# A change to a kernel

A Trainium2 kernel in raw Bass. Each change is traced through the code before it is run; then its result is given, and at the end why.

## The kernel

This version passes the check below.

~~~python
import concourse.bass as bass
from concourse import mybir
from contextlib import ExitStack
B = 512
D = 128
N_TABLES = 26
F = N_TABLES + 1
P = 128
TILES = B // P
SLOTS = 32
COLS = 28
PAIR_COLS = (F + 1) // 2
CHUNKS = (PAIR_COLS + 3) // 4
H1, H2 = 512, 256
PART = 125
ONEHOT = [5, 9, 21, 22, 2, 3, 4]
GATHERED = [f for f in range(N_TABLES) if f not in ONEHOT]
FEATURE_OF_SLOT = [0] + [f + 1 for f in ONEHOT] + [f + 1 for f in GATHERED]
SLOT_ONEHOT = 1
SLOT_GATHERED = 1 + len(ONEHOT)
GROUP = 4
GROUPS = [list(range(g, min(g + GROUP, len(GATHERED)))) for g in range(0, len(GATHERED), GROUP)]
BIAS_ROW = 64
ON_DVE = []
ROWS_AFTER = [[(0, 1), (1, 3), (3, 5), (5, 5)], [(0, 1), (1, 2), (2, 3), (3, 5)], [(0, 1), (1, 1), (1, 2), (2, 3)]]
RING = 5
MADE_FIRST = 4
RING_ACT = 4
def by_act(rows, c):
    return c == rows - 1 or rows > 8 and c == rows // 2
LAST = TILES - 1
BATCH = 32
BATCHES = [(t, s) for t in range(TILES) for s in range(0, P, BATCH)]
PARTS_POOL = [(0, 64), (64, 96)]
PIECES = [(t, 0, H1) for t in range(LAST)] + [(LAST, 0, H1 // 2), (LAST, H1 // 2, H1)]
def order():
    n, groups = len(ONEHOT), len(GROUPS)
    def rows(t, first, end=groups):
        return [x for g in range(first, min(end, groups)) for x in (("rows", t, g), ("out", "rows", t, g))]
    steps = [("make", 0, 0), ("split", 0), ("make", 0, 1), ("out", "dense")]
    for i in range(n):
        steps += [("onehot", i)]
        if i + 1 < n:
            steps += [("split", i + 1), ("make", i + 1, 0), ("make", i + 1, 1)]
        else:
            steps += [("weights", 0)]
        steps += [("out", "onehot", i)]
        if i >= 1:
            steps += rows(0, i - 1, i)
    steps += rows(0, n - 1)
    def pairs(b):
        return [("gram", b), ("pairs", b)]
    for t in range(LAST):
        for q in range(4):
            steps += pairs(4 * t + q)
            if t == 0:
                steps += [*rows(t + 1, *ROWS_AFTER[t][q]), ("weights", q + 1)]
            elif q == 0:
                steps += rows(t + 1, *ROWS_AFTER[t][q])
            elif q == 1:
                steps += [("one", t - 1), *rows(t + 1, *ROWS_AFTER[t][q])]
            elif q == 2:
                steps += [("hidden", t - 1), ("out", "hidden", t - 1), *rows(t + 1, *ROWS_AFTER[t][q])]
            else:
                steps += [("bias", t - 1), ("two", t - 1), *rows(t + 1, *ROWS_AFTER[t][q])]
        steps += [("parts", t)]
    t, b = LAST - 1, 4 * LAST
    return steps + [*rows(LAST, 3, 4), ("one", t), *rows(LAST, 4), ("hidden", t), ("out", "hidden", t),
                    *pairs(b), *pairs(b + 1), *pairs(b + 2), *pairs(b + 3), ("parts", LAST), ("bias", t), ("two", t),
                    ("one", LAST), ("one", LAST + 1), ("hidden", LAST), ("out", "hidden", LAST), ("bias", LAST),
                    ("hidden", LAST + 1), ("out", "hidden", LAST + 1), ("two", LAST)]
def tower(nc, dense, ids, ids_by_table, tables, w1_pairs, w1_dense, b1, w2, b2, w3, identity, row_ids,
          pair_mask, out):
    fp32, f32r, i32 = mybir.dt.float32, mybir.dt.float32r, mybir.dt.int32
    ALU, ACT = mybir.AluOpType, mybir.ActivationFunctionType
    n_onehot = len(ONEHOT)
    rows_per_part = [tables[f].shape[0] // PART for f in ONEHOT]
    max_rows = max(rows_per_part)
    with ExitStack() as ctx:
        def sb(name, shape, dt=fp32):
            return ctx.enter_context(nc.sbuf_tensor(name, shape, dt))
        def sem(name):
            return ctx.enter_context(nc.semaphore(name))
        index = sb("index", [P, TILES, N_TABLES], i32)
        onehot_ids = [sb(f"onehot_ids{i}", [P, B], i32) for i in range(3)]
        ident = sb("ident", [P, P])
        row_id = sb("row_id", [P, 4, max_rows])
        mask = sb("mask", [P, CHUNKS], i32)
        dense_rows = sb("dense_rows", [P, TILES, D])
        rows = sb("rows", [P, 2, len(GATHERED), D])
        XT = sb("XT", [P, TILES, P, SLOTS])
        tables_raw = sb("tables_raw", [P, 2 * max_rows * D])
        table = [tables_raw[:, i * max_rows * D:(i + 1) * max_rows * D].rearrange("p (r d) -> p r d", d=D)
                 for i in range(2)]
        table_hi = [sb(f"table_hi{i}", [P, max_rows, D], f32r) for i in range(2)]
        table_lo = [sb(f"table_lo{i}", [P, max_rows, D], f32r) for i in range(2)]
        onehot_dve = [sb(f"onehot_dve{i}", [P, B], f32r) for i in range(RING)]
        onehot_act = [sb(f"onehot_act{i}", [P, B], f32r) for i in range(RING_ACT)]
        distance = sb("distance", [P, B])
        Z = sb("Z", [P, CHUNKS, 2, P])
        w1_raw = tables_raw[:, 0:CHUNKS * H1].rearrange("p (c n) -> p c n", n=H1)
        w1d = sb("w1d", [P, 2, H1])
        w2s = sb("w2s", [P, H1 // P, H2])
        Zp = [sb(f"Z_{x}", [P, 2, CHUNKS, P], f32r) for x in "hl"]
        denseT = [sb(f"denseT_{x}", [P, TILES, P], f32r) for x in "hl"]
        w1p = [sb(f"w1p_{x}", [P, CHUNKS, H1], f32r) for x in "hl"]
        w1s = [sb(f"w1s_{x}", [P, H1], f32r) for x in "hl"]
        ones = sb("ones", [1, P])
        h1 = sb("h1", [P, 2, H1])
        h1T = sb("h1T", [P, H1 // P, P])
        b2s = sb("b2s", [1, H2])
        w3s = sb("w3s", [P, H2])
        h2w = sb("h2w", [P, H2])
        y = sb("y", [P, TILES])
        gram = ctx.enter_context(nc.psum_tensor("gram", [P, 4, 512], fp32))
        featT = ctx.enter_context(nc.psum_tensor("featT", [P, 2, 512], fp32))
        ps1 = [ctx.enter_context(nc.psum_tensor("ps1", [P, H1], fp32))[:, :]] * LAST
        ps1 += [gram[:, half, 0:H1 // 2] for half in range(2)]
        ps2 = ctx.enter_context(nc.psum_tensor("ps2", [P, 512], fp32))[:, 0:H2]
        index_loaded = sem("index_loaded")
        row_id_loaded = sem("row_id_loaded")
        ident_loaded = sem("ident_loaded")
        mask_loaded = sem("mask_loaded")
        ids_loaded = [sem(f"ids_loaded{i}") for i in range(3)]
        dense_loaded = sem("dense_loaded")
        w1d_loaded = sem("w1d_loaded")
        w1_loaded = sem("w1_loaded")
        w2_loaded = sem("w2_loaded")
        table_loaded = [sem(f"table_loaded{i}") for i in range(2)]
        gathered = [[sem(f"gathered{t}_{g}") for g in range(len(GROUPS))] for t in range(TILES)]
        padded = sem("padded")
        w1_summed = sem("w1_summed")
        weights_hi = sem("weights_hi")
        weights_lo = sem("weights_lo")
        bias_row = sem("bias_row")
        hi_ready = sem("hi_ready")
        lo_ready = sem("lo_ready")
        onehot_ready = sem("onehot_ready")
        distance_ready = sem("distance_ready")
        onehot_ready_act = sem("onehot_ready_act")
        onehot_used = sem("onehot_used")
        featT_ready = sem("featT_ready")
        featT_act = sem("featT_act")
        featT_dve = sem("featT_dve")
        dense_hi = sem("dense_hi")
        dense_lo = sem("dense_lo")
        gram_ready = sem("gram_ready")
        base_copied = sem("base_copied")
        pairs_done = sem("pairs_done")
        Zhi_ready = sem("Zhi_ready")
        Zlo_ready = sem("Zlo_ready")
        Zhi_pool = sem("Zhi_pool")
        Zlo_pool = sem("Zlo_pool")
        ps1_ready = sem("ps1_ready")
        h1_ready = sem("h1_ready")
        ps2_ready = sem("ps2_ready")
        h2_ready = sem("h2_ready")
        ones_ready = sem("ones_ready")
        y_ready = sem("y_ready")
        stored = sem("stored")
        banks = [("dense",)] + [s for s in order() if s[0] in ("rows", "hidden")]
        act_banks = [s[1:] for s in order() if s[0] == "out" and s[1:] not in ON_DVE]
        dve_banks = [s[1:] for s in order() if s[0] == "out" and s[1:] in ON_DVE]
        blocks = [(i, c) for i in range(n_onehot) for c in range(rows_per_part[i])]
        dve_blocks = [b for b in blocks if not by_act(rows_per_part[b[0]], b[1])]
        act_blocks = [b for b in blocks if by_act(rows_per_part[b[0]], b[1])]
        def written(bank):
            if bank[0] == "onehot":
                return onehot_used, sum(rows_per_part[:bank[1] + 1])
            return featT_ready, banks.index(bank) + 1
        def copied_out(bank):
            if bank in act_banks:
                return featT_act, act_banks.index(bank) + 1
            return featT_dve, dve_banks.index(bank) + 1
        def bank_to_XT(bank):
            if bank[0] == "onehot":
                src = gram[:, bank[1] % 4, :]
                return XT[:, :, :, SLOT_ONEHOT + bank[1]], src.rearrange("d (p t) -> d t p", t=TILES)
            src = featT[:, banks.index(bank) % 2, :]
            if bank[0] == "dense":
                return XT[:, :, :, 0], src.rearrange("d (t p) -> d t p", t=TILES)
            _, t, g = bank
            k = len(GROUPS[g])
            s = SLOT_GATHERED + GROUPS[g][0]
            return (XT[:, t, :, s:s + k].rearrange("d p s -> d s p"),
                    src[:, 0:k * P].rearrange("d (s p) -> d s p", s=k))
        def pair_block(batch, i, j, first, count):
            t, s0 = BATCHES[batch]
            bank = 2 * (batch % 2)
            src = gram[32 * i:32 * i + 32, bank:bank + 2, 0:4 * 4 * COLS]
            at = COLS * i + first
            src = src.rearrange("p b (q c) -> p b q c", q=4)[:, :, :, at:at + 4 * (count - 1) + 1:4]
            dst = Z[32 * j:32 * j + 32, 0:count, t % 2, s0:s0 + BATCH]
            dst = dst.rearrange("p k (b q i) -> p b q k i", b=2, q=4)[:, :, :, :, i]
            return dst, src
        def pairs_of(t):
            return 16 * sum(b[0] <= t for b in BATCHES)
        tail = slice(0, BIAS_ROW + 1)
        weights = [((w1_summed, 1), w1s[0][:, :], w1s[1][:, :], w1d[:, 0, :])]
        weights += [((w1_loaded, 16 * 3), w1p[0][:, c, :], w1p[1][:, c, :], w1_raw[:, c, :])
                    for c in range(CHUNKS - 1)]
        weights += [((w1_loaded, 16 * 3), w1p[0][tail, CHUNKS - 1, :], w1p[1][tail, CHUNKS - 1, :],
                     w1_raw[tail, CHUNKS - 1, :])]
        block = ctx.enter_context(nc.Block())
        @block.sync
        def _(sp):
            def load_table(i):
                r = rows_per_part[i]
                if i >= 3:
                    sp.wait_ge(onehot_ready, sum(b[0] <= i - 3 for b in dve_blocks))
                    sp.wait_ge(onehot_ready_act, sum(b[0] <= i - 3 for b in act_blocks))
                sp.dma_start(onehot_ids[i % 3][0:PART, :],
                             ids_by_table[i:i + 1, :].to_broadcast([PART, B])).then_inc(ids_loaded[i % 3], 16)
                if i >= 2:
                    sp.wait_ge(hi_ready, i - 1)
                    sp.wait_ge(lo_ready, i - 1)
                sp.dma_start(table[i % 2][0:PART, 0:r, :],
                             tables[ONEHOT[i]].rearrange("(p r) d -> p r d", r=r)).then_inc(table_loaded[i % 2], 16)
            sp.dma_start(index[:, :, :], ids.rearrange("(p t) f -> p t f", t=TILES)).then_inc(index_loaded, 16)
            sp.dma_start(row_id[:, :, :], row_ids).then_inc(row_id_loaded, 16)
            load_table(0)
            sp.dma_start(ident[:, :], identity).then_inc(ident_loaded, 16)
            sp.dma_start(dense_rows[:, :, :], dense.rearrange("(p t) d -> p t d", t=TILES)).then_inc(dense_loaded, 16)
            load_table(1)
            sp.dma_start(mask[:, :], pair_mask).then_inc(mask_loaded, 16)
            load_table(2)
            sp.dma_start(w1d[:, :, :], w1_dense.rearrange("(c p) n -> p c n", c=2)).then_inc(w1d_loaded, 16)
            sp.dma_start(w2s[:, :, :], w2.rearrange("(c p) n -> p c n", p=P)).then_inc(w2_loaded, 16)
            sp.dma_start(b2s[:, :], b2.unsqueeze(0)).then_inc(w2_loaded, 16)
            sp.dma_start(w3s[:, :], w3.rearrange("n o -> o n").to_broadcast([P, H2])).then_inc(w2_loaded, 16)
            for i in range(3, n_onehot):
                load_table(i)
            sp.wait_ge(hi_ready, n_onehot)
            sp.wait_ge(lo_ready, n_onehot)
            sp.dma_start(w1_raw[:, 0:CHUNKS - 1, :], w1_pairs[:, 0:CHUNKS - 1, :]).then_inc(w1_loaded, 16)
            sp.dma_start(w1_raw[0:BIAS_ROW, CHUNKS - 1, :], w1_pairs[0:BIAS_ROW, CHUNKS - 1, :]).then_inc(w1_loaded, 16)
            sp.dma_start(w1_raw[BIAS_ROW:BIAS_ROW + 1, CHUNKS - 1, :], b1.unsqueeze(0)).then_inc(w1_loaded, 16)
            sp.wait_ge(y_ready, TILES)
            sp.dma_start(out.rearrange("(p t) n -> p (t n)", t=TILES), y[:, :]).then_inc(stored, 16)
            sp.wait_ge(stored, 16)
        @block.gpsimd
        def _(pool):
            pool.wait_ge(index_loaded, 16)
            for t in range(TILES):
                for g, group in enumerate(GROUPS):
                    if t >= 2:
                        pool.wait_ge(*written(("rows", t - 2, g)))
                    for k in group:
                        f = GATHERED[k]
                        pool.indirect_dma_start(
                            rows[:, t % 2, k, :], None, tables[f],
                            bass.IndirectOffsetOnAxis(ap=index[:, t, f:f + 1], axis=0),
                        ).then_inc(gathered[t][g], 16)
            pool.wait_ge(ps1_ready, LAST - 1)
            for n, (first, end) in enumerate(PARTS_POOL):
                pool.wait_ge(pairs_done, 16 * (4 * LAST + end // BATCH))
                whole = Z[:, :, LAST % 2, first:end]
                high = Zp[0][:, LAST % 2, :, first:end]
                nc.gpsimd.tensor_copy(high, whole).then_inc(Zhi_pool, 1)
                pool.wait_ge(Zhi_pool, n + 1)
                nc.gpsimd.tensor_tensor(Zp[1][:, LAST % 2, :, first:end], whole, high.bitcast(fp32),
                                        ALU.subtract).then_inc(Zlo_pool, 1)
        @block.scalar
        def _(act):
            def copy(dst, src):
                return nc.scalar.activation(dst, src, ACT.Copy)
            for step, *a in order():
                if step == "split":
                    i, = a
                    r = rows_per_part[i]
                    act.wait_ge(table_loaded[i % 2], 16 * (i // 2 + 1))
                    if i >= 2:
                        act.wait_ge(*written(("onehot", i - 2)))
                    copy(table_hi[i % 2][0:PART, 0:r, :], table[i % 2][0:PART, 0:r, :]).then_inc(hi_ready, 1)
                elif step == "make" and a[1] == 1:
                    i = a[0]
                    act.wait_ge(row_id_loaded, 16)
                    act.wait_ge(ids_loaded[i % 3], 16 * (i // 3 + 1))
                    for n, (_, c) in enumerate(act_blocks):
                        if act_blocks[n][0] != i:
                            continue
                        if n:
                            act.wait_ge(onehot_ready_act, n)
                        nc.scalar.activation(distance[0:PART, :], onehot_ids[i % 3][0:PART, :], ACT.Abs,
                                             bias=row_id[0:PART, 2 + int(rows_per_part[i] == max_rows), c:c + 1],
                                             ).then_inc(distance_ready, 1)
                        act.wait_ge(distance_ready, n + 1)
                        if n >= RING_ACT:
                            act.wait_ge(onehot_used, blocks.index(act_blocks[n - RING_ACT]) + 1)
                        nc.scalar.activation(onehot_act[n % RING_ACT][0:PART, :], distance[0:PART, :], ACT.Relu,
                                             bias=1.0, scale=-1.0).then_inc(onehot_ready_act, 1)
                elif step == "out" and a[0] == "hidden":
                    bank = tuple(a)
                    t, first, end = PIECES[a[1]]
                    act.wait_ge(*written(bank))
                    if t >= 1:
                        act.wait_ge(ps2_ready, t)
                    src = featT[:, banks.index(bank) % 2, 0:end - first].rearrange("n (c p) -> n c p", p=P)
                    copy(h1T[:, first // P:end // P, :], src).then_inc(featT_act, 1)
                elif step == "out" and tuple(a) in act_banks:
                    act.wait_ge(*written(tuple(a)))
                    dst, src = bank_to_XT(tuple(a))
                    if a[0] == "dense":
                        copy(denseT[0][:, :, :], src).then_inc(dense_hi, 1)
                    copy(dst, src).then_inc(featT_act, 1)
                elif step == "weights":
                    piece, = a
                    act.wait_ge(*weights[piece][0])
                    _, high, _, raw = weights[piece]
                    copy(high, raw).then_inc(weights_hi, 1)
                elif step == "pairs":
                    batch, = a
                    t = BATCHES[batch][0]
                    if t >= 2:
                        act.wait_ge(Zlo_ready, 2 * (t - 1))
                    act.wait_ge(gram_ready, batch + 1)
                    for i in range(4):
                        for j in range(4):
                            count = len(range(j, PAIR_COLS, 4))
                            dst, src = pair_block(batch, i, j, PAIR_COLS - 1 + j, count)
                            copy(dst, src).then_inc(base_copied, 1)
                elif step == "one":
                    piece, = a
                    t, first, end = PIECES[piece]
                    act.wait_ge(ps1_ready, piece + 1)
                    if t >= 2:
                        act.wait_ge(*written(("hidden", t - 2)))
                    nc.scalar.activation(h1[:, t % 2, first:end], ps1[piece], ACT.Relu).then_inc(h1_ready, 1)
        @block.vector
        def _(dve):
            def low(dst, whole, high):
                return nc.vector.tensor_tensor(dst, whole, high.bitcast(fp32), ALU.subtract)
            nc.vector.memset(XT[:, :, :, F:SLOTS], 0.0).then_inc(padded, 1)
            nc.vector.memset(Z[BIAS_ROW:P, CHUNKS - 1, :, :], 1.0).then_inc(bias_row, 1)
            nc.vector.memset(ones[:, :], 1.0).then_inc(ones_ready, 1)
            dve.wait_ge(row_id_loaded, 16)
            for step, *a in order():
                if step == "split":
                    i, = a
                    r = rows_per_part[i]
                    dve.wait_ge(hi_ready, i + 1)
                    if i >= 2:
                        dve.wait_ge(*written(("onehot", i - 2)))
                    low(table_lo[i % 2][0:PART, 0:r, :], table[i % 2][0:PART, 0:r, :],
                        table_hi[i % 2][0:PART, 0:r, :]).then_inc(lo_ready, 1)
                elif step == "make":
                    i, rest = a
                    r = rows_per_part[i]
                    dve.wait_ge(ids_loaded[i % 3], 16 * (i // 3 + 1))
                    for n, (_, c) in enumerate(dve_blocks):
                        if dve_blocks[n][0] != i or (c >= min(MADE_FIRST, r)) != rest:
                            continue
                        if n >= RING:
                            dve.wait_ge(onehot_used, blocks.index(dve_blocks[n - RING]) + 1)
                        nc.vector.tensor_scalar(onehot_dve[n % RING][0:PART, :], onehot_ids[i % 3][0:PART, :],
                                                row_id[0:PART, int(r == max_rows), c:c + 1], None,
                                                ALU.is_equal).then_inc(onehot_ready, 1)
                elif step == "out" and a[0] == "dense":
                    dve.wait_ge(dense_hi, 1)
                    dve.wait_ge(featT_act, 1)
                    low(denseT[1][:, :, :], featT[:, 0, :].rearrange("d (t p) -> d t p", t=TILES),
                        denseT[0][:, :, :]).then_inc(dense_lo, 1)
                elif step == "out" and tuple(a) in dve_banks:
                    dve.wait_ge(*written(tuple(a)))
                    nc.vector.tensor_copy(*bank_to_XT(tuple(a))).then_inc(featT_dve, 1)
                elif step == "weights":
                    piece, = a
                    if piece == 0:
                        dve.wait_ge(w1d_loaded, 16)
                        nc.vector.tensor_tensor(w1d[:, 0, :], w1d[:, 0, :], w1d[:, 1, :],
                                                ALU.add).then_inc(w1_summed, 1)
                    dve.wait_ge(weights_hi, piece + 1)
                    _, high, lo, raw = weights[piece]
                    low(lo, raw, high).then_inc(weights_lo, 1)
                elif step == "pairs":
                    batch, = a
                    if batch == 0:
                        dve.wait_ge(mask_loaded, 16)
                    for i in range(4):
                        dve.wait_ge(base_copied, 16 * batch + 4 * (i + 1))
                        for j in range(4):
                            count = len(range(j, PAIR_COLS - 1, 4))
                            dst, src = pair_block(batch, i, j, j, count)
                            m = mask[32 * j:32 * j + 32, 0:count].unsqueeze(1).unsqueeze(1)
                            nc.vector.copy_predicated(dst, m.to_broadcast([32, 2, 4, count]),
                                                      src).then_inc(pairs_done, 1)
                elif step == "parts":
                    t, = a
                    if t == 0:
                        dve.wait_ge(bias_row, 1)
                    dve.wait_ge(pairs_done, pairs_of(t))
                    if t >= 2:
                        dve.wait_ge(ps1_ready, t - 1)
                    pieces = [(slice(0, 2), slice(0, P)), (slice(2, CHUNKS), slice(0, P))]
                    if t == LAST:
                        pieces = [(slice(0, CHUNKS), slice(P - BATCH, P))]
                    for n, (c, samples) in enumerate(pieces):
                        whole = Z[:, c, t % 2, samples]
                        high = Zp[0][:, t % 2, c, samples]
                        nc.vector.tensor_copy(high, whole).then_inc(Zhi_ready, 1)
                        dve.wait_ge(Zhi_ready, 2 * t + n + 1)
                        low(Zp[1][:, t % 2, c, samples], whole, high).then_inc(Zlo_ready, 1)
                elif step == "two":
                    t, = a
                    dve.wait_ge(ps2_ready, t + 1)
                    if t >= 1:
                        dve.wait_ge(y_ready, t)
                    nc.vector.scalar_tensor_tensor(h2w[:, :], ps2, 0.0, w3s[:, :], ALU.max,
                                                   ALU.mult).then_inc(h2_ready, 1)
                    dve.wait_ge(h2_ready, t + 1)
                    nc.vector.reduce_sum(y[:, t:t + 1], h2w[:, :], mybir.AxisListType.X).then_inc(y_ready, 1)
        @block.tensor
        def _(pe):
            def bank_free(bank):
                n = banks.index(bank)
                if n >= 2:
                    pe.wait_ge(*copied_out(banks[n - 2]))
                if n == 2:
                    pe.wait_ge(dense_lo, 1)
            def product(dst, x, w, first, last):
                for n, (i, j) in enumerate(((0, 0), (0, 1), (1, 0))):
                    mm = nc.tensor.matmul(dst, x[i], w[j], start=first and n == 0, stop=last and n == 2)
                return mm
            pe.wait_ge(ident_loaded, 16)
            pe.wait_ge(dense_loaded, 16)
            for t in range(TILES):
                last = nc.tensor.transpose(featT[:, 0, t * P:(t + 1) * P], dense_rows[:, t, :], ident[:, :])
            last.then_inc(featT_ready, 1)
            for step, *a in order():
                if step == "onehot":
                    i, = a
                    if i >= 4:
                        pe.wait_ge(*copied_out(("onehot", i - 4)))
                    pe.wait_ge(hi_ready, i + 1)
                    pe.wait_ge(lo_ready, i + 1)
                    r = rows_per_part[i]
                    for c in range(r):
                        if by_act(r, c):
                            m = act_blocks.index((i, c))
                            pe.wait_ge(onehot_ready_act, m + 1)
                            x = onehot_act[m % RING_ACT]
                        else:
                            m = dve_blocks.index((i, c))
                            pe.wait_ge(onehot_ready, m + 1)
                            x = onehot_dve[m % RING]
                        for part in (table_hi, table_lo):
                            last = nc.tensor.matmul(gram[:, i % 4, :], part[i % 2][0:PART, c, :], x[0:PART, :],
                                                    start=(c == 0 and part is table_hi),
                                                    stop=(c == r - 1 and part is table_lo))
                        last.then_inc(onehot_used, 1)
                elif step == "rows":
                    t, g = a
                    n = banks.index(("rows", t, g))
                    bank_free(("rows", t, g))
                    pe.wait_ge(gathered[t][g], 16 * len(GROUPS[g]))
                    for s, k in enumerate(GROUPS[g]):
                        last = nc.tensor.transpose(featT[:, n % 2, s * P:(s + 1) * P], rows[:, t % 2, k, :],
                                                   ident[:, :])
                    last.then_inc(featT_ready, 1)
                elif step == "gram":
                    batch, = a
                    t, s0 = BATCHES[batch]
                    bank = 2 * (batch % 2)
                    pe.wait_ge(padded, 1)
                    for b in (("onehot", n_onehot - 1), ("rows", t, len(GROUPS) - 2), ("rows", t, len(GROUPS) - 1)):
                        pe.wait_ge(*copied_out(b))
                    if batch >= 2:
                        pe.wait_ge(pairs_done, 16 * (batch - 1))
                    for q in range(BATCH // 4):
                        s = s0 + 4 * q
                        last = nc.tensor.matmul(gram[:, bank + q // 4, q % 4 * 4 * COLS:(q % 4 + 1) * 4 * COLS],
                                                XT[:, t, s:s + 4, :], XT[:, t, s:s + 4, 0:COLS],
                                                start=True, stop=True)
                    last.then_inc(gram_ready, 1)
                elif step == "one":
                    piece, = a
                    t, first, end = PIECES[piece]
                    cols = slice(first, end)
                    if t == 0:
                        pe.wait_ge(weights_lo, len(weights))
                        pe.wait_ge(dense_lo, 1)
                    elif t < LAST:
                        pe.wait_ge(h1_ready, t)
                    else:
                        pe.wait_ge(pairs_done, 16 * (len(BATCHES) - 1))
                    product(ps1[piece], [x[:, t, :] for x in denseT], [w[:, cols] for w in w1s], True, False)
                    for c in range(CHUNKS):
                        if t < LAST:
                            pe.wait_ge(Zlo_ready, 2 * t + c // 2 + 1)
                        elif c == 0:
                            pe.wait_ge(Zlo_ready, 2 * LAST + 1)
                            pe.wait_ge(Zlo_pool, len(PARTS_POOL))
                        k = P if c < CHUNKS - 1 else BIAS_ROW + 1
                        last = product(ps1[piece], [x[0:k, t % 2, c, :] for x in Zp],
                                       [w[0:k, c, cols] for w in w1p], False, c == CHUNKS - 1)
                    last.then_inc(ps1_ready, 1)
                elif step == "hidden":
                    piece, = a
                    t, first, end = PIECES[piece]
                    n = banks.index(("hidden", piece))
                    bank_free(("hidden", piece))
                    pe.wait_ge(h1_ready, piece + 1)
                    for c in range(first, end, P):
                        last = nc.tensor.transpose(featT[:, n % 2, c - first:c - first + P], h1[:, t % 2, c:c + P],
                                                   ident[:, :])
                    last.then_inc(featT_ready, 1)
                elif step == "bias":
                    t, = a
                    if t == 0:
                        pe.wait_ge(ones_ready, 1)
                        pe.wait_ge(w2_loaded, 16 * 3)
                    else:
                        pe.wait_ge(h2_ready, t)
                    nc.tensor.matmul(ps2, ones[:, :], b2s[:, :], start=True, stop=False)
                elif step == "two":
                    t, = a
                    for c in range(H1 // P):
                        for piece, (tile, first, _) in enumerate(PIECES):
                            if tile == t and first == c * P:
                                pe.wait_ge(*copied_out(("hidden", piece)))
                        last = nc.tensor.matmul(ps2, h1T[:, c, :], w2s[:, c, :], start=False,
                                                stop=c == H1 // P - 1)
                    last.then_inc(ps2_ready, 1)
def kernel(**inputs):
    import numpy as np
    import concourse.bacc as bacc
    from concourse.bass_utils import run_bass_kernel_spmd
    w1 = np.asarray(inputs["W_top1"])
    w1_pairs = np.zeros((P, CHUNKS, H1), w1.dtype)
    pair_mask = np.zeros((P, CHUNKS), np.int32)
    for k in range(PAIR_COLS):
        c, j = divmod(k, 4)
        for s in range(F):
            near = k + 1 <= s <= k + 13
            pair_mask[32 * j + s, c] = near and k < PAIR_COLS - 1
            if k == PAIR_COLS - 1:
                partner = F - 1 if s < PAIR_COLS - 1 else None
            else:
                partner = None if s == k else k if near else k + 13
            if partner is not None:
                a, b = sorted((FEATURE_OF_SLOT[s], FEATURE_OF_SLOT[partner]))
                w1_pairs[32 * j + s, c] = w1[D + a * F - a * (a + 1) // 2 + b - a - 1]
    w1_dense = np.concatenate([w1[0:D], w1[-D:]])
    ids = np.asarray(inputs["ids"])
    sizes = [inputs[f"tbl_{f}"].shape[0] // PART for f in ONEHOT]
    row_ids = np.zeros((P, 4, max(sizes)), np.float32)
    for w, r in enumerate((min(sizes), max(sizes))):
        row_ids[:, w, 0:r] = np.arange(P)[:, None] * r + np.arange(r)[None, :]
        row_ids[:, 2 + w, 0:r] = -row_ids[:, w, 0:r]
    nc = bacc.Bacc("TRN2", target_bir_lowering=False, num_devices=1)
    arrays = {}
    def given(name, a):
        arrays[name] = np.ascontiguousarray(a)
        return nc.dram_tensor(name, arrays[name].shape, mybir.dt.from_np(arrays[name].dtype),
                              kind="ExternalInput").ap()
    out = nc.dram_tensor("out_0", (B, 1), mybir.dt.float32, kind="ExternalOutput").ap()
    tower(
        nc,
        given("dense", inputs["r_dense_features"]),
        given("ids", ids),
        given("ids_by_table", ids.T[ONEHOT]),
        [given(f"tbl_{f}", inputs[f"tbl_{f}"]) for f in range(N_TABLES)],
        given("w1_pairs", w1_pairs),
        given("w1_dense", w1_dense),
        given("b1", inputs["b_top1"]),
        given("w2", inputs["W_top2"]),
        given("b2", inputs["b_top2"]),
        given("w3", inputs["W_top3"]),
        given("identity", np.eye(P, dtype=np.float32)),
        given("row_ids", row_ids),
        given("pair_mask", pair_mask),
        out,
    )
    result = run_bass_kernel_spmd(nc, [arrays], core_ids=[0])
    return result.results[0]["out_0"]
~~~

## The check

Each version is built for the chip and then run in the instruction-level simulator with its race detector on. The run must end, and the outputs must be finite and agree with the reference within bounds. A version can fail by a data race, a semaphore race, a deadlock, NaN or inf, wrong values, a read of memory that it has not written, or a refusal by the build. The simulator fills memory that was never written with NaN and refuses most reads of bytes that still belong to an earlier tile. The race detector takes semaphore waits and drains, with what follows from them, as order. Queue order serves between TensorE's matmuls and transposes, except in the row-tile case below; on another engine it does not order a compute instruction's write after an earlier compute instruction's read, whatever the distance. It also counts as data races, when nothing orders them, two engines on one PSUM bank and 32-partition quadrant, reads included; two matmuls from different row tiles of one tiling mode into one bank and quadrant; and two Pool instructions in which different Q7 cores both read or both write the same 16 partitions, the cores being counted from each operand's start partition. A wait on an engine's compute instruction covers its earlier compute instructions. Most reads of SBUF or PSUM bytes last written under another tensor's name are refused, padding included.

## Change 1, to the kernel above

~~~diff
--- before.py
+++ after.py
@@ -14,18 +14,22 @@
 H1, H2 = 512, 256
 PART = 125
 ONEHOT = [5, 9, 21, 22, 2, 3, 4]
-GATHERED = [f for f in range(N_TABLES) if f not in ONEHOT]
+PARTLY, PARTLY_FROM = 6, 2
+GATHERED = [f for f in range(N_TABLES) if f not in ONEHOT + [PARTLY]] + [PARTLY]
 FEATURE_OF_SLOT = [0] + [f + 1 for f in ONEHOT] + [f + 1 for f in GATHERED]
 SLOT_ONEHOT = 1
 SLOT_GATHERED = 1 + len(ONEHOT)
 GROUP = 4
 GROUPS = [list(range(g, min(g + GROUP, len(GATHERED)))) for g in range(0, len(GATHERED), GROUP)]
+def group(t, g):
+    return [k for k in GROUPS[g] if t < PARTLY_FROM or GATHERED[k] != PARTLY]
 BIAS_ROW = 64
 ON_DVE = []
 ROWS_AFTER = [[(0, 1), (1, 3), (3, 5), (5, 5)], [(0, 1), (1, 2), (2, 3), (3, 5)], [(0, 1), (1, 1), (1, 2), (2, 3)]]
-RING = 5
-MADE_FIRST = 4
-RING_ACT = 4
+WARM_UP = 12
+RING = 7
+MADE_FIRST = 6
+RING_ACT = 3
 def by_act(rows, c):
     return c == rows - 1 or rows > 8 and c == rows // 2
 LAST = TILES - 1
@@ -37,13 +41,17 @@
     n, groups = len(ONEHOT), len(GROUPS)
     def rows(t, first, end=groups):
         return [x for g in range(first, min(end, groups)) for x in (("rows", t, g), ("out", "rows", t, g))]
-    steps = [("make", 0, 0), ("split", 0), ("make", 0, 1), ("out", "dense")]
+    steps = [("make", 0, 0), ("split", 0), ("make", 0, 1)]
     for i in range(n):
         steps += [("onehot", i)]
+        if i == 0:
+            steps += [("dense",)]
         if i + 1 < n:
             steps += [("split", i + 1), ("make", i + 1, 0), ("make", i + 1, 1)]
         else:
             steps += [("weights", 0)]
+        if i == 0:
+            steps += [("out", "dense")]
         steps += [("out", "onehot", i)]
         if i >= 1:
             steps += rows(0, i - 1, i)
@@ -55,10 +63,16 @@
             steps += pairs(4 * t + q)
             if t == 0:
                 steps += [*rows(t + 1, *ROWS_AFTER[t][q]), ("weights", q + 1)]
+                if q == 3:
+                    steps += [("split", n)]
             elif q == 0:
                 steps += rows(t + 1, *ROWS_AFTER[t][q])
+                if t == 1:
+                    steps += [("make", n, 0), ("make", n, 1)]
             elif q == 1:
                 steps += [("one", t - 1), *rows(t + 1, *ROWS_AFTER[t][q])]
+                if t == 1:
+                    steps += [("onehot", n), ("out", "onehot", n)]
             elif q == 2:
                 steps += [("hidden", t - 1), ("out", "hidden", t - 1), *rows(t + 1, *ROWS_AFTER[t][q])]
             else:
@@ -74,7 +88,7 @@
     fp32, f32r, i32 = mybir.dt.float32, mybir.dt.float32r, mybir.dt.int32
     ALU, ACT = mybir.AluOpType, mybir.ActivationFunctionType
     n_onehot = len(ONEHOT)
-    rows_per_part = [tables[f].shape[0] // PART for f in ONEHOT]
+    rows_per_part = [tables[f].shape[0] // PART for f in ONEHOT + [PARTLY]]
     max_rows = max(rows_per_part)
     with ExitStack() as ctx:
         def sb(name, shape, dt=fp32):
@@ -105,7 +119,7 @@
         denseT = [sb(f"denseT_{x}", [P, TILES, P], f32r) for x in "hl"]
         w1p = [sb(f"w1p_{x}", [P, CHUNKS, H1], f32r) for x in "hl"]
         w1s = [sb(f"w1s_{x}", [P, H1], f32r) for x in "hl"]
-        ones = sb("ones", [1, P])
+        ones = sb("ones", [P, P])
         h1 = sb("h1", [P, 2, H1])
         h1T = sb("h1T", [P, H1 // P, P])
         b2s = sb("b2s", [1, H2])
@@ -158,14 +172,23 @@
         ones_ready = sem("ones_ready")
         y_ready = sem("y_ready")
         stored = sem("stored")
-        banks = [("dense",)] + [s for s in order() if s[0] in ("rows", "hidden")]
+        banks = [("dense",)] + [s for s in order() if s[0] in ("rows", "hidden") or s == ("onehot", n_onehot)]
         act_banks = [s[1:] for s in order() if s[0] == "out" and s[1:] not in ON_DVE]
         dve_banks = [s[1:] for s in order() if s[0] == "out" and s[1:] in ON_DVE]
-        blocks = [(i, c) for i in range(n_onehot) for c in range(rows_per_part[i])]
+        blocks = [(i, c) for i in range(n_onehot + 1) for c in range(rows_per_part[i])]
         dve_blocks = [b for b in blocks if not by_act(rows_per_part[b[0]], b[1])]
         act_blocks = [b for b in blocks if by_act(rows_per_part[b[0]], b[1])]
+        def block(ring, i):
+            return ring[0:PART, 0:B if i < n_onehot else (TILES - PARTLY_FROM) * P]
+        def ids_of(i):
+            ids = onehot_ids[i % 3][0:PART, :]
+            if i < n_onehot:
+                return ids
+            return ids.rearrange("c (p t) -> c t p", t=TILES)[:, PARTLY_FROM:TILES, :]
+        def as_ids(block, i):
+            return block if i < n_onehot else block.rearrange("c (t p) -> c t p", p=P)
         def written(bank):
-            if bank[0] == "onehot":
+            if bank[0] == "onehot" and bank[1] < n_onehot:
                 return onehot_used, sum(rows_per_part[:bank[1] + 1])
             return featT_ready, banks.index(bank) + 1
         def copied_out(bank):
@@ -173,6 +196,9 @@
                 return featT_act, act_banks.index(bank) + 1
             return featT_dve, dve_banks.index(bank) + 1
         def bank_to_XT(bank):
+            if bank == ("onehot", n_onehot):
+                src = featT[:, banks.index(bank) % 2, 0:(TILES - PARTLY_FROM) * P]
+                return (XT[:, PARTLY_FROM:TILES, :, F - 1], src.rearrange("d (t p) -> d t p", p=P))
             if bank[0] == "onehot":
                 src = gram[:, bank[1] % 4, :]
                 return XT[:, :, :, SLOT_ONEHOT + bank[1]], src.rearrange("d (p t) -> d t p", t=TILES)
@@ -180,7 +206,7 @@
             if bank[0] == "dense":
                 return XT[:, :, :, 0], src.rearrange("d (t p) -> d t p", t=TILES)
             _, t, g = bank
-            k = len(GROUPS[g])
+            k = len(group(t, g))
             s = SLOT_GATHERED + GROUPS[g][0]
             return (XT[:, t, :, s:s + k].rearrange("d p s -> d s p"),
                     src[:, 0:k * P].rearrange("d (s p) -> d s p", s=k))
@@ -201,8 +227,8 @@
                     for c in range(CHUNKS - 1)]
         weights += [((w1_loaded, 16 * 3), w1p[0][tail, CHUNKS - 1, :], w1p[1][tail, CHUNKS - 1, :],
                      w1_raw[tail, CHUNKS - 1, :])]
-        block = ctx.enter_context(nc.Block())
-        @block.sync
+        program = ctx.enter_context(nc.Block())
+        @program.sync
         def _(sp):
             def load_table(i):
                 r = rows_per_part[i]
@@ -215,7 +241,7 @@
                     sp.wait_ge(hi_ready, i - 1)
                     sp.wait_ge(lo_ready, i - 1)
                 sp.dma_start(table[i % 2][0:PART, 0:r, :],
-                             tables[ONEHOT[i]].rearrange("(p r) d -> p r d", r=r)).then_inc(table_loaded[i % 2], 16)
+                             tables[(ONEHOT + [PARTLY])[i]].rearrange("(p r) d -> p r d", r=r)).then_inc(table_loaded[i % 2], 16)
             sp.dma_start(index[:, :, :], ids.rearrange("(p t) f -> p t f", t=TILES)).then_inc(index_loaded, 16)
             sp.dma_start(row_id[:, :, :], row_ids).then_inc(row_id_loaded, 16)
             load_table(0)
@@ -235,17 +261,20 @@
             sp.dma_start(w1_raw[:, 0:CHUNKS - 1, :], w1_pairs[:, 0:CHUNKS - 1, :]).then_inc(w1_loaded, 16)
             sp.dma_start(w1_raw[0:BIAS_ROW, CHUNKS - 1, :], w1_pairs[0:BIAS_ROW, CHUNKS - 1, :]).then_inc(w1_loaded, 16)
             sp.dma_start(w1_raw[BIAS_ROW:BIAS_ROW + 1, CHUNKS - 1, :], b1.unsqueeze(0)).then_inc(w1_loaded, 16)
+            sp.wait_ge(weights_hi, len(weights))
+            sp.wait_ge(weights_lo, len(weights))
+            load_table(n_onehot)
             sp.wait_ge(y_ready, TILES)
             sp.dma_start(out.rearrange("(p t) n -> p (t n)", t=TILES), y[:, :]).then_inc(stored, 16)
             sp.wait_ge(stored, 16)
-        @block.gpsimd
+        @program.gpsimd
         def _(pool):
             pool.wait_ge(index_loaded, 16)
             for t in range(TILES):
-                for g, group in enumerate(GROUPS):
+                for g in range(len(GROUPS)):
                     if t >= 2:
                         pool.wait_ge(*written(("rows", t - 2, g)))
-                    for k in group:
+                    for k in group(t, g):
                         f = GATHERED[k]
                         pool.indirect_dma_start(
                             rows[:, t % 2, k, :], None, tables[f],
@@ -260,7 +289,7 @@
                 pool.wait_ge(Zhi_pool, n + 1)
                 nc.gpsimd.tensor_tensor(Zp[1][:, LAST % 2, :, first:end], whole, high.bitcast(fp32),
                                         ALU.subtract).then_inc(Zlo_pool, 1)
-        @block.scalar
+        @program.scalar
         def _(act):
             def copy(dst, src):
                 return nc.scalar.activation(dst, src, ACT.Copy)
@@ -281,13 +310,13 @@
                             continue
                         if n:
                             act.wait_ge(onehot_ready_act, n)
-                        nc.scalar.activation(distance[0:PART, :], onehot_ids[i % 3][0:PART, :], ACT.Abs,
+                        nc.scalar.activation(as_ids(block(distance, i), i), ids_of(i), ACT.Abs,
                                              bias=row_id[0:PART, 2 + int(rows_per_part[i] == max_rows), c:c + 1],
                                              ).then_inc(distance_ready, 1)
                         act.wait_ge(distance_ready, n + 1)
                         if n >= RING_ACT:
                             act.wait_ge(onehot_used, blocks.index(act_blocks[n - RING_ACT]) + 1)
-                        nc.scalar.activation(onehot_act[n % RING_ACT][0:PART, :], distance[0:PART, :], ACT.Relu,
+                        nc.scalar.activation(block(onehot_act[n % RING_ACT], i), block(distance, i), ACT.Relu,
                                              bias=1.0, scale=-1.0).then_inc(onehot_ready_act, 1)
                 elif step == "out" and a[0] == "hidden":
                     bank = tuple(a)
@@ -326,13 +355,13 @@
                     if t >= 2:
                         act.wait_ge(*written(("hidden", t - 2)))
                     nc.scalar.activation(h1[:, t % 2, first:end], ps1[piece], ACT.Relu).then_inc(h1_ready, 1)
-        @block.vector
+        @program.vector
         def _(dve):
             def low(dst, whole, high):
                 return nc.vector.tensor_tensor(dst, whole, high.bitcast(fp32), ALU.subtract)
+            nc.vector.memset(ones[:, :], 1.0).then_inc(ones_ready, 1)
             nc.vector.memset(XT[:, :, :, F:SLOTS], 0.0).then_inc(padded, 1)
             nc.vector.memset(Z[BIAS_ROW:P, CHUNKS - 1, :, :], 1.0).then_inc(bias_row, 1)
-            nc.vector.memset(ones[:, :], 1.0).then_inc(ones_ready, 1)
             dve.wait_ge(row_id_loaded, 16)
             for step, *a in order():
                 if step == "split":
@@ -352,7 +381,7 @@
                             continue
                         if n >= RING:
                             dve.wait_ge(onehot_used, blocks.index(dve_blocks[n - RING]) + 1)
-                        nc.vector.tensor_scalar(onehot_dve[n % RING][0:PART, :], onehot_ids[i % 3][0:PART, :],
+                        nc.vector.tensor_scalar(as_ids(block(onehot_dve[n % RING], i), i), ids_of(i),
                                                 row_id[0:PART, int(r == max_rows), c:c + 1], None,
                                                 ALU.is_equal).then_inc(onehot_ready, 1)
                 elif step == "out" and a[0] == "dense":
@@ -409,7 +438,7 @@
                                                    ALU.mult).then_inc(h2_ready, 1)
                     dve.wait_ge(h2_ready, t + 1)
                     nc.vector.reduce_sum(y[:, t:t + 1], h2w[:, :], mybir.AxisListType.X).then_inc(y_ready, 1)
-        @block.tensor
+        @program.tensor
         def _(pe):
             def bank_free(bank):
                 n = banks.index(bank)
@@ -421,20 +450,23 @@
                 for n, (i, j) in enumerate(((0, 0), (0, 1), (1, 0))):
                     mm = nc.tensor.matmul(dst, x[i], w[j], start=first and n == 0, stop=last and n == 2)
                 return mm
-            pe.wait_ge(ident_loaded, 16)
-            pe.wait_ge(dense_loaded, 16)
-            for t in range(TILES):
-                last = nc.tensor.transpose(featT[:, 0, t * P:(t + 1) * P], dense_rows[:, t, :], ident[:, :])
-            last.then_inc(featT_ready, 1)
+            pe.wait_ge(ones_ready, 1)
+            for _ in range(WARM_UP):
+                nc.tensor.matmul(ps2[:, 0:P], ones[:, :], ones[:, :], start=True, stop=True)
             for step, *a in order():
                 if step == "onehot":
                     i, = a
-                    if i >= 4:
+                    if i == n_onehot:
+                        bank_free(("onehot", i))
+                    elif i >= 4:
                         pe.wait_ge(*copied_out(("onehot", i - 4)))
                     pe.wait_ge(hi_ready, i + 1)
-                    pe.wait_ge(lo_ready, i + 1)
                     r = rows_per_part[i]
-                    for c in range(r):
+                    ahead = MADE_FIRST if i == 0 else 1
+                    products = [(c, part) for part in (table_hi, table_lo) for c in range(ahead)]
+                    products += [(c, part) for c in range(ahead, r) for part in (table_hi, table_lo)]
+                    bank = gram[:, i % 4, :] if i < n_onehot else featT[:, banks.index(("onehot", i)) % 2, 0:(TILES - PARTLY_FROM) * P]
+                    for c, part in products:
                         if by_act(r, c):
                             m = act_blocks.index((i, c))
                             pe.wait_ge(onehot_ready_act, m + 1)
@@ -443,11 +475,19 @@
                             m = dve_blocks.index((i, c))
                             pe.wait_ge(onehot_ready, m + 1)
                             x = onehot_dve[m % RING]
-                        for part in (table_hi, table_lo):
-                            last = nc.tensor.matmul(gram[:, i % 4, :], part[i % 2][0:PART, c, :], x[0:PART, :],
-                                                    start=(c == 0 and part is table_hi),
-                                                    stop=(c == r - 1 and part is table_lo))
-                        last.then_inc(onehot_used, 1)
+                        if part is table_lo:
+                            pe.wait_ge(lo_ready, i + 1)
+                        mm = nc.tensor.matmul(bank, part[i % 2][0:PART, c, :], block(x, i),
+                                              start=(c == 0 and part is table_hi),
+                                              stop=(c == r - 1 and part is table_lo))
+                        if part is table_lo:
+                            mm.then_inc(onehot_used if (i, c) != (n_onehot, r - 1) else featT_ready, 1)
+                elif step == "dense":
+                    pe.wait_ge(ident_loaded, 16)
+                    pe.wait_ge(dense_loaded, 16)
+                    for t in range(TILES):
+                        last = nc.tensor.transpose(featT[:, 0, t * P:(t + 1) * P], dense_rows[:, t, :], ident[:, :])
+                    last.then_inc(featT_ready, 1)
                 elif step == "rows":
                     t, g = a
                     n = banks.index(("rows", t, g))
@@ -462,7 +502,7 @@
                     t, s0 = BATCHES[batch]
                     bank = 2 * (batch % 2)
                     pe.wait_ge(padded, 1)
-                    for b in (("onehot", n_onehot - 1), ("rows", t, len(GROUPS) - 2), ("rows", t, len(GROUPS) - 1)):
+                    for b in (("onehot", n_onehot - (t < PARTLY_FROM)), ("rows", t, len(GROUPS) - 2), ("rows", t, len(GROUPS) - 1)):
                         pe.wait_ge(*copied_out(b))
                     if batch >= 2:
                         pe.wait_ge(pairs_done, 16 * (batch - 1))
@@ -511,7 +551,7 @@
                         pe.wait_ge(w2_loaded, 16 * 3)
                     else:
                         pe.wait_ge(h2_ready, t)
-                    nc.tensor.matmul(ps2, ones[:, :], b2s[:, :], start=True, stop=False)
+                    nc.tensor.matmul(ps2, ones[0:1, :], b2s[:, :], start=True, stop=False)
                 elif step == "two":
                     t, = a
                     for c in range(H1 // P):
@@ -558,7 +598,7 @@
         nc,
         given("dense", inputs["r_dense_features"]),
         given("ids", ids),
-        given("ids_by_table", ids.T[ONEHOT]),
+        given("ids_by_table", ids.T[ONEHOT + [PARTLY]]),
         [given(f"tbl_{f}", inputs[f"tbl_{f}"]) for f in range(N_TABLES)],
         given("w1_pairs", w1_pairs),
         given("w1_dense", w1_dense),
~~~

### Trace

1. Hunks in order.
- Constants: `PARTLY, PARTLY_FROM = 6, 2`. Table 6 moves to the end of `GATHERED`, `group(t, g)` is new, `RING` 5→7, `MADE_FIRST` 4→6, `RING_ACT` 4→3, `WARM_UP = 12`.
- `order()`: `("dense",)` follows `("onehot", 0)`, and `("split", 7)`, `("make", 7, ·)`, `("onehot", 7)` and its "out" are added.
- `rows_per_part` has 8 entries, and `ones` is [P, P].
- `banks` takes in `("onehot", 7)`, with helpers `block`, `ids_of`, `as_ids` and changes in `written` and `bank_to_XT`.
- SP: `load_table(7)` after waits on both weights semaphores.
- Pool: gathers over `group(t, g)`.
- ACT and DVE: one-hot operands go through the helpers, and the `ones` memset comes first.
- PE: warm-up into `ps2`, reordered hi/lo products, dense transposes as a step, a different one-hot wait in "gram", `ones[0:1, :]` in "bias".
- Host: `ids_by_table` gets a row for table 6.

2. Groups. `GATHERED` holds 26 - 7 = 19 entries, with table 6 at k = 18. `GROUPS` is [0..3], [4..7], [8..11], [12..15], [16, 17, 18]. `group(0, 4)` and `group(1, 4)` have three entries. `group(2, 4)` and `group(3, 4)` have two, [16, 17].

3. Start of PE. The warm-up writes `ps2[:, 0:P]` from `ones`, which DVE's memset fills first, and `pe.wait_ge(ones_ready, 1)` covers the read. The later "bias" matmul has `start=True` on the same bank, so no warm-up sum survives. Nobody reads `ps2` before that. `ones[0:1, :]` against `b2s` is one partition on each side, K = 1.

4. One-hot 0 with `ahead = 6`. Products are hi for c = 0..5, then lo for c = 0..5, then pairs from 6 on. DVE makes six blocks in ("make", 0, 0) before waiting for `hi_ready` in ("split", 0). Does the ring of 7 block it? Block n = 7 waits for `onehot_used` ≥ 1, which comes with the lo product of c = 0, needing only `lo_ready` ≥ 1. DVE gives that in the split before the remaining makes. The cycle is open. `start` is set only for (c 0, hi), and `stop` for (r-1, lo), which is last.

5. Does the moved dense step upset bank counts? PE increments `featT_ready` to 1 after one-hot 0 and before the first rows step, which follows one-hot 1. `banks[0]` is dense, so `written(("dense",))` is still 1. ACT's "out dense" follows ("make", 1, 1), whose needs are table 1 ids and one-hot uses that PE reaches without it. Bank 2's user waits `dense_lo`, as in `bank_free`. No hang here.

6. Table 7 load. SP waits `weights_hi` ≥ 5 and `weights_lo` ≥ 5 (1 + 3 + 1 pieces). Steps ("weights", 0..4) all occur by t = 0, q = 3, and ("split", 7) follows them, so ACT and DVE do not hold up SP. The load writes `table[1]`, which overlaps `w1_raw`, whose readers are covered by those waits. `table_loaded[1]` is raised by tables 1, 3, 5, 7 to 64, and the split waits 16 * (7 // 2 + 1) = 64. `ids_loaded[1]` reaches 48 with 1, 4, 7, matching the wait.

7. Host arrays: `row_ids` takes sizes from `ONEHOT` alone, while `max_rows` now includes table 6. A mismatch would arise if table 6 had more rows than the others. The table sizes are not printed, so nothing is concluded. Space: the rings gain 2 * 2 KiB - 2 KiB and `ones` adds 512 bytes at most, while the total depends on the same unprinted sizes.

8. One-hot 7's bank. It is in `banks` in PE order after rows (2, 1), and `bank_free` waits for the copy-out two banks back. The last lo product raises `featT_ready` instead of `onehot_used`; earlier ones raise `onehot_used`. No later block waits for use of (7, r-1). `written(("onehot", 7))` goes to `featT_ready`. `block(x, 7)` is 256 columns wide, as is the bank slice. `ids_of(7)` selects `t` = 2, 3 of the (p t) order, in agreement with the destination `XT[:, 2:4, :, F - 1]`. "gram" waits for its copy-out from t = 2 on.

9. The rows step for t = 2, g = 4. Pool now runs `for k in group(t, g):` with `.then_inc(gathered[t][g], 16)`: two DMAs, so `gathered[2][4]` ends at 32. What does PE wait for? The diff's hunk around it ends at `n = banks.index(("rows", t, g))` (old line 453, new 493) and the next starts at `t, s0 = BATCHES[batch]` (old 462, new 502). The eight lines between keep the same offset, so they are unchanged:
`pe.wait_ge(gathered[t][g], 16 * len(GROUPS[g]))`
`for s, k in enumerate(GROUPS[g]):`
The value is 16 * 3 = 48. For t = 0 and 1, 48 arrives. For t = 2 only 32 arrives. Each `gathered` semaphore is separate per (t, g), and no other instruction raises it. The Trainium skill's page on DMA says a DMA's completion adds its 16 and no more, so 48 cannot be met.

10. Is that step reached? `ROWS_AFTER[1]` is (0,1), (1,2), (2,3), (3,5), so ("rows", 2, 4) comes after pairs batch 7. Its earlier needs (bank free, one-hot 7 at q = 1, Pool's waits on rows (0, g)) are all reachable by steps 4 to 8. PE stops there. Then ("gram", 8) never runs, ACT waits at ("out", "rows", 2, 4), DVE waits for `base_copied`, and SP waits for `y_ready` ≥ 4. Pool's own wait for `ps1_ready` ≥ 2 is also unmet.

11. Could a race show earlier? The reduced `RING_ACT` of 3 is guarded by the wait on `act_blocks[n - RING_ACT]`, and the DVE ring likewise. `distance` is rewritten only after `onehot_ready_act` ≥ n. The featT banks alternate under `copied_out`. None opens.

12. Weighing. The unmet wait of 48 against 32 holds on every schedule. The unprinted size of table 6 leaves a small chance of an earlier refusal. The forecast is a hang of TensorE at rows (2, 4).

Verdict before the run: it deadlocks (chance of passing: 2 in 100).

### Result

The version deadlocked.

~~~text
DeadlockException: Deadlock detected!
simulate(): machine quiescent with 24 timeline(s) still parked — deadlock:
  core 0 I-107: parked on SemWait { wait: SyncWait { sync_type: semaphore, id: 161, ant_name: Some("y_ready"), wait_mode: sem_ge_imm, wait_value: Some(4), wait_reg: None }, receive_overhead_ns: 0 }
  core 0 I-1178: parked on SemWait { wait: SyncWait { sync_type: semaphore, id: 150, ant_name: Some("base_copied"), wait_mode: sem_ge_imm, wait_value: Some(132), wait_reg: None }, receive_overhead_ns: 7 }
  core 0 I-1979: parked on SemWait { wait: SyncWait { sync_type: semaphore, id: 127, ant_name: Some("gathered2_4"), wait_mode: sem_ge_imm, wait_value: Some(48), wait_reg: None }, receive_overhead_ns: 29 }
[cut]
~~~

## Trying a fix

Step 9 found it: `I-1979` is the rows (2, 4) wait, `gathered2_4` for 48 with 32 supplied. `base_copied` 132 (16 * 8 + 4, batch 8) and `y_ready` 4 follow from it. The transpose loop also still takes `GROUPS[g]`, so both lines need `group(t, g)`.

~~~diff
--- before.py
+++ after.py
@@ -493,6 +493,6 @@
                     n = banks.index(("rows", t, g))
                     bank_free(("rows", t, g))
-                    pe.wait_ge(gathered[t][g], 16 * len(GROUPS[g]))
-                    for s, k in enumerate(GROUPS[g]):
+                    pe.wait_ge(gathered[t][g], 16 * len(group(t, g)))
+                    for s, k in enumerate(group(t, g)):
                         last = nc.tensor.transpose(featT[:, n % 2, s * P:(s + 1) * P], rows[:, t % 2, k, :],
                                                    ident[:, :])
~~~

PE now waits for 32 on `gathered2_4` and `gathered3_4`, as Pool supplies, and transposes only k = 16 and 17, matching the two slots that `bank_to_XT` copies. Slot 26 of tiles 2 and 3 comes from one-hot 7 alone. What remains is hidden by the hang: `row_ids` holds only the smallest and largest sizes of `ONEHOT`, so a table 6 of another size below the largest would give wrong values. That size is not printed; the rest of the tail keeps its old order. Chance of passing: 88 in 100.

The patched version passed the check.

The passing run confirms the patched wait and loop together, and that no second fault was hidden; neither line was tested alone, and the patched version was not run on a chip. The patch cures the fault: both gathers of a smaller group are still awaited. It adds no order beyond that and gives up no part of the change. The forecast's concern over the size of table 6 did not come true.

## Why change 1 failed

A wait for at least a count ends only if the increments reach that count. The Trainium skill's page on debugging hangs names unsatisfiable semaphore waits as a cause of hangs, so a chip would hang too (not run). Before the change, Pool and TensorE both took the full `GROUPS[g]` for every tile, so gathers and wait agreed.

The trace in hindsight. The forecast of a hang was right. Steps 9 and 10 decided it, and both hold.

Step 6's "overlaps `w1_raw`" rests on `max_rows`, which is not printed. Step 4 assumes that table 5 has at least six row blocks, and its six blocks by DVE also need `by_act` to give none of c = 0..5 to ACT, which holds for 7, 8 or at least 12 row blocks. Its "needing only `lo_ready` ≥ 1" is false: the lo product of c = 0 stands in PE's queue behind the six hi products, which need `hi_ready` and their own blocks. Those are all supplied without any one-hot use, so the step's conclusion stands. Step 9 inferred from the hunk offsets that the TensorE lines were unchanged, and the message bears this out for the wait.

The first run settles step 7's doubt about an earlier refusal, since the program was built and ran up to rows (2, 4). The patched version's pass settles the doubt about `row_ids`: the outputs agreed with the reference. The trace named no second fault, and the patched version showed none.

To carry over. When a change makes the number of DMAs per group depend on the tile, recompute every wait value and consumer loop over that group for each count that a tile can have, including lines outside the diff's hunks.
